# A change to a kernel

A Trainium2 kernel in raw Bass. Each change is traced through the code before it is run; then its result is given, and at the end why.

## The inputs

From the reference program:

~~~python
kernel_name = 'mk_flamingo_gated_d2_seqx_r4_8584e7'
~~~

The reference program's inputs, by name, type and shape:

~~~text
x: float32 [8, 256, 512]
ctx_2048: float32 [8, 256, 512]
g_xattn: float32 [2]
g_ffn: float32 [2]
L0_xattn_Wi: float32 [1536, 16]
L0_xattn_bi: float32 [16]
L0_xattn_Wf: float32 [1536, 16]
L0_xattn_bf: float32 [16]
L0_xattn_ln_scale: float32 [512]
L0_ffn_w1: float32 [2048, 512]
L0_ffn_w2: float32 [2048, 512]
L0_ffn_w3: float32 [512, 2048]
L1_xattn_Wq: float32 [512, 2048]
L1_xattn_Wk: float32 [512, 512]
L1_xattn_Wv: float32 [512, 512]
L1_xattn_Wo: float32 [2048, 512]
L1_xattn_q_norm_w: float32 [128]
L1_xattn_k_norm_w: float32 [128]
L1_ffn_pweight: float32 [512, 512, 4]
L1_ffn_nweight: float32 [512, 512, 4]
L1_ffn_exps: float32 [4]
L1_ffn_bexps: float32 [4]
L1_ffn_mask_weight: float32 [4]
L1_ffn_scale: float32 [1]
L1_ffn_pbias: float32 [512, 4]
L1_ffn_nbias: float32 [512, 4]
L1_ffn_biasscale: float32 [1]
~~~

## The kernel

This version passes the check below. Parts that the changes do not touch are left out, as marked.

~~~python
from contextlib import ExitStack, contextmanager
import concourse.bass as bass
from concourse import mybir
DT = mybir.dt
F32, F32R, BF16 = DT.float32, DT.float32r, DT.bfloat16
ALU = mybir.AluOpType
ACT = mybir.ActivationFunctionType
AX = mybir.AxisListType
P = 128
B, S, E = 8, 256, 512
TPB = S // P
NT = B * TPB
EC = E // P
# ... lines 14 to 30 left out
class Core:
    def __init__(self, nc, ctx, t):
        self.nc, self.ctx, self.t = nc, ctx, t
        self.ident = self.sb(ctx, "ident", [P, P], F32)
# ... lines 35 to 38 left out
        self.bank = [ctx.enter_context(nc.psum_tensor(f"bank{i}", [P, 512], F32)) for i in range(8)]
# ... lines 40 to 62 left out
def constants(core):
    nc, t = core.nc, core.t
    with ExitStack() as ph:
# ... lines 66 to 73 left out
        def _(pool):
            pool.memset(core.ident[:], 0.0).then_inc(zeroed, 1)
# ... lines 76 to 79 left out
            for m in (core.ident, core.ident_bf):
# ... lines 81 to 88 left out
NKV, HD = 4, 128
# ... lines 90 to 93 left out
def phase1_setup(core, ph, w):
    nc, t = core.nc, core.t
    with ExitStack() as st:
# ... lines 97 to 102 left out
        zeroed, padded, hi_done, lo_done, made = (core.sem(f"p1w_{n}") for n in ("zeroed", "padded", "hi", "lo", "made"))
# ... lines 104 to 148 left out
        def _(act):
            act.wait_ge(padded, 2)
            act.activation(w["wg_hi"][:], wgp[:], ACT.Copy).then_inc(hi_done, 1)
            act.wait_ge(kl, 32)
            act.activation(w["wkv_hi"][:], wkv[:], ACT.Copy).then_inc(hi_done, 1)
def phase1(core, last_store=None):
    nc, t = core.nc, core.t
    with ExitStack() as ph:
        sb = lambda name, shape, dt=F32: core.sb(ph, name, shape, dt)
        w = {
# ... lines 159 to 163 left out
            "ms": sb("ms", [96, 2, S], BF16), "stack": sb("stack", [P, S]),
            "ones_row": sb("ones_row", [NH, S]), "v_aug": sb("v_aug", [P, 2, TPB, NH, VW]),
# ... lines 166 to 171 left out
        xT_hi, xT_lo, cT_hi, cT_lo = (sb(n, [P, 2, EC, S], F32R) for n in ("xT_hi", "xT_lo", "cT_hi", "cT_lo"))
        f_pre, n_abs, e_abs, l_abs, log_f, F, a_row, M_row, resid1, resid2 = (
            sb(n, [NH, S]) for n in ("f_pre", "n_abs", "e_abs", "l_abs", "log_f", "F_cum", "a_row", "M_row", "resid1", "resid2"))
        mid = sb("mid", [NH, S], BF16)
# ... lines 176 to 185 left out
        k_hat = sb("k_hat", [P, TPB, NKV, HD])
        k_ss, k_me, k_rs = (sb(n, [P, TPB * NKV]) for n in ("k_ss", "k_me", "k_rs"))
        kT_out = sb("kT_out", [P, NKV, S])
        v_out = sb("v_out", [P, TPB, E])
        ring = core.bank[0:2]
        small = core.bank[2]
        psE, psS, psH = core.bank[3:5], core.bank[5:7], core.bank[7]
        names = ("x_in ctx_in st chain pool_var pool_rstd xln_rdy tr hi lo gates g_abs g_exp g_ln ms_rdy stack_rdy "
                 "small_tr small_used en_rdy v_cp kv_mm kv_ev k_sq k_ms k_rs k_hat kt_tr kt_ev store E_mm D_rdy S_mm C_rdy "
# ... lines 195 to 199 left out
        def _(sp):
# ... lines 201 to 210 left out
            def store(b):
                sp.wait_ge(s["kt_ev"], 2 * (b + 1))
                sp.wait_ge(s["kv_ev"], 4 * (b + 1))
                fence(sp, s["sp_fence"])
                sp.dma_start(core.kT_d[bass.ds(b, 1), :, :].rearrange("a p n -> p (a n)"),
                             kT_out[:].rearrange("p a b -> p (a b)")).then_inc(s["store"], 16)
                sp.dma_start(core.v_d[bass.ds(b, 1), :, :].rearrange("a p n -> p (a n)"),
                             v_out[:].rearrange("p a b -> p (a b)")).then_inc(s["store"], 16)
                sp.wait_ge(s["store"], 32 * (b + 1))
                fence(sp, s["sp_fence"])
            load(0)
            def turn_i(i):
                load(i + 1)
                store(i)
# ... lines 225 to 227 left out
            store(B - 1)
        @block.vector
        def _(dve):
# ... lines 231 to 250 left out
            def lo_parts(b, p, fills):
                for f in fills:
                    dve.wait_ge(s["hi"], 4 * b + f + 1)
                    hi, lo = (xT_hi, xT_lo) if f < 2 else (cT_hi, cT_lo)
                    j = f % 2
                    dve.tensor_tensor(lo[:, p, :, j * P:(j + 1) * P], ring[f % 2][:].rearrange("p (c n) -> p c n", c=EC),
                                      hi[:, p, :, j * P:(j + 1) * P].bitcast(F32), ALU.subtract).then_inc(s["lo"], 1)
            def gate_rows(b, p):
                dve.wait_ge(s["gates"], b + 1)
                ch.link(dve.tensor_scalar(f_pre[:], small[32:32 + NH, 0:S], w["b_f"][32:32 + NH, :], None, ALU.add))
                dve.scalar_tensor_tensor(out=n_abs[:], in0=f_pre[:], scalar=-1.0, in1=f_pre[:], op0=ALU.mult,
                                         op1=ALU.min).then_inc(s["g_abs"], 1)
            def gate_scans(b, p):
                dve.wait_ge(s["g_ln"], b + 1)
                ch.link(dve.scalar_tensor_tensor(out=log_f[:], in0=f_pre[:], scalar=0.0, in1=l_abs[:], op0=ALU.min,
                                                 op1=ALU.subtract))
                ch.link(dve.tensor_tensor_scan(F[:], w["ones_row"][:], log_f[:], 0.0, ALU.mult, ALU.add))
                ch.link(dve.scalar_tensor_tensor(out=a_row[:], in0=small[0:NH, 0:S], scalar=w["b_i"][0:NH, :], in1=F[:],
                                                 op0=ALU.add, op1=ALU.subtract))
                ch.link(dve.tensor_tensor_scan(M_row[:], a_row[:], a_row[:], -3e38, ALU.max, ALU.max))
            def gate_parts(b, p):
                dve.wait_ge(s["small_tr"], b)
                dve.tensor_copy(w["stack"][0:NH, :], a_row[:])
                dve.scalar_tensor_tensor(out=w["stack"][32:32 + NH, :], in0=M_row[:], scalar=-1.0, in1=F[:], op0=ALU.mult,
                                         op1=ALU.subtract).then_inc(s["stack_rdy"], 1)
                ch.link(dve.tensor_scalar(w["ms"][0:NH, p, :], M_row[:], -1.0, None, ALU.mult))
                ch.link(dve.scalar_tensor_tensor(out=resid1[:], in0=M_row[:], scalar=-1.0, in1=w["ms"][0:NH, p, :],
                                                 op0=ALU.mult, op1=ALU.subtract))
                ch.link(dve.tensor_copy(mid[:], resid1[:]))
                dve.tensor_copy(w["ms"][32:32 + NH, p, :], mid[:])
                dve.tensor_tensor(w["ms"][64:64 + NH, p, :], resid1[:], mid[:], ALU.subtract).then_inc(s["ms_rdy"], 1)
            def key_stats(b, p):
                dve.wait_ge(s["k_sq"], b + 1)
                ch.link(dve.tensor_reduce(k_ss[:], k_sq[:].rearrange("p t n d -> p (t n) d"), AX.X, ALU.add))
                dve.tensor_scalar(k_me[:], k_ss[:], 1.0 / HD, RMS_EPS, ALU.mult, ALU.add).then_inc(s["k_ms"], 1)
            def weighted(b, p, h):
                dve.wait_ge(s["S_mm"], NH * b + h + 1)
                dve.wait_ge(s["D_rdy"], NH * b + h + 1)
                if h >= 2:
                    dve.wait_ge(s["CV_mm"], NH * b + h - 1)
                else:
                    dve.wait_ge(s["CV_mm"], NH * b)
                dve.scalar_tensor_tensor(out=C[:, h % 2, :], in0=psS[h % 2][:, 0:BLK], scalar=DH ** -0.5, in1=D[:, h % 2, :],
                                         op0=ALU.mult, op1=ALU.mult).then_inc(s["C_rdy"], 1)
            def head_norm(b, p):
                h4 = h_raw[:, p, :, :, :].rearrange("p t h d -> p (t h) d")
                dve.wait_ge(s["h_ev"], 4 * (b + 1))
                dve.wait_ge(s["e_n"], b + 1)
                hc.link(dve.scalar_tensor_tensor(out=n_abs_s[:], in0=h4[:, :, DH], scalar=-1.0, in1=h4[:, :, DH],
                                                 op0=ALU.mult, op1=ALU.max))
                hc.link(dve.scalar_tensor_tensor(out=n_den[:], in0=n_abs_s[:], scalar=MLSTM_EPS,
                                                 in1=e_norm_eps[:, p, :, :].rearrange("p t h -> p (t h)"), op0=ALU.add, op1=ALU.max))
                hc.link(dve.reciprocal(n_inv[:], n_den[:]))
                dve.wait_ge(s["h_out"], b)
                hc.link(dve.tensor_tensor(h_n[:], h4[:, :, 0:DH], n_inv[:].unsqueeze(2).to_broadcast([P, TPB * NH, DH]),
                                          ALU.mult))
                hc.link(dve.tensor_reduce(h_mu[:], h_n[:], AX.X, ALU.add))
                dve.scalar_tensor_tensor(out=h_n[:], in0=h_mu[:].unsqueeze(2).to_broadcast([P, TPB * NH, DH]), scalar=-1.0 / DH,
                                         in1=h_n[:], op0=ALU.mult, op1=ALU.add).then_inc(s["h_cent"], 1)
            def head_var(b, p):
                dve.wait_ge(s["h_sq"], b + 1)
                hc.link(dve.tensor_reduce(h_ss[:], h_sq[:], AX.X, ALU.add))
                dve.tensor_scalar(h_ve[:], h_ss[:], 1.0 / DH, MLSTM_EPS, ALU.mult, ALU.add).then_inc(s["h_var"], 1)
            def heads(b, p, nxt, prev):
                if prev is not None:
                    hc.start(NHC * prev)
                if nxt is not None:
                    ch.start(NCH * nxt)
                for h in range(NH):
                    if nxt is not None:
                        if h == 0:
                            layer_norm(nxt, 1 - p)
                        if h == 1:
                            normalised(nxt, 1 - p)
                        if h == 2:
# ... lines 326 to 343 stand in the diff
            layer_norm(0, 0)
            normalised(0, 0)
            lo_parts(0, 0, range(4))
            gate_rows(0, 0)
            gate_scans(0, 0)
            gate_parts(0, 0)
            key_stats(0, 0)
            assert ch.n == NCH, ch.n
            def turn_i(i):
                heads(2 * i + 1, 1, 2 * i + 2, 2 * i)
                heads(2 * i + 2, 0, 2 * i + 3, 2 * i + 1)
            heads(0, 0, 1, None)
            turn_i(0)
            with dve.Fori(1, B // 2 - 1) as i:
                turn_i(i)
            heads(B - 1, 1, None, B - 2)
            hc.start(NHC * (B - 1))
            head_norm(B - 1, 1)
            head_var(B - 1, 1)
            assert hc.n == NHC, hc.n
        @block.gpsimd
        def _(pool):
            def proj_a(b, p):
                pool.wait_ge(s["pool_var"], b + 1)
                pool.tensor_tensor(rstd[:], veps[:], core.neg_half[:, 0:TPB], ALU.pow).then_inc(s["pool_rstd"], 1)
            def value_copy(b, p):
                pool.wait_ge(s["ctx_in"], 16 * (b + 1))
                if not (isinstance(b, int) and b < 2):
                    pool.wait_ge(s["CV_mm"], NH * (b - 1))
                fence(pool, s["pool_fence"])
                pool.tensor_copy(w["v_aug"][:, p, :, :, 0:DH], ctx_in[:].rearrange("p t (h d) -> p t h d", h=NH)).then_inc(s["v_cp"], 1)
            def proj_b(b, p):
                pool.wait_ge(s["kv_ev"], 4 * b + 2)
                pool.tensor_tensor(k_sq[:], k_raw[:], k_raw[:], ALU.mult).then_inc(s["k_sq"], 1)
                pool.wait_ge(s["en_rdy"], b + 1)
                fence(pool, s["pool_fence"])
                pool.tensor_scalar(e_norm_eps[:, p, :, :], e_norm[:, p, :, :], MLSTM_EPS, None, ALU.add).then_inc(s["e_n"], 1)
                pool.wait_ge(s["k_ms"], b + 1)
                pool.tensor_tensor(k_rs[:], k_me[:], core.neg_half[:, 0:TPB * NKV], ALU.pow).then_inc(s["k_rs"], 1)
                pool.wait_ge(s["k_rs"], 2 * b + 1)
                pool.wait_ge(s["kt_tr"], 2 * b)
                kf = k_hat[:].rearrange("p t n d -> p (t n) d")
                pool.tensor_tensor(kf, k_raw[:].rearrange("p t n d -> p (t n) d"),
                                   k_rs[:].unsqueeze(2).to_broadcast([P, TPB * NKV, HD]), ALU.mult).then_inc(s["k_rs"], 1)
                pool.wait_ge(s["k_rs"], 2 * b + 2)
                pool.tensor_tensor(kf, kf, w["w_qk"][:].unsqueeze(1).to_broadcast([P, TPB * NKV, HD]),
                                   ALU.mult).then_inc(s["k_hat"], 1)
            def head_square(b):
                pool.wait_ge(s["h_cent"], b + 1)
                pool.tensor_tensor(h_sq[:], h_n[:], h_n[:], ALU.mult).then_inc(s["h_sq"], 1)
            def epilogue(b):
                pool.wait_ge(s["h_var"], b + 1)
                pool.tensor_tensor(h_rs[:], h_ve[:], neg_half32, ALU.pow).then_inc(s["h_cent2"], 1)
                pool.wait_ge(s["h_cent2"], 3 * b + 1)
                pool.tensor_tensor(h_n[:], h_n[:], h_rs[:].unsqueeze(2).to_broadcast([P, TPB * NH, DH]), ALU.mult).then_inc(s["h_cent2"], 1)
                pool.wait_ge(s["h_cent2"], 3 * b + 2)
                hx = h_n[:].rearrange("p (t h) d -> p t (h d)", t=TPB)
                pool.tensor_tensor(hx, hx, w["ln_g"][:].unsqueeze(1).to_broadcast([P, TPB, E]), ALU.mult).then_inc(s["h_cent2"], 1)
                pool.wait_ge(s["h_cent2"], 3 * b + 3)
                xs = core.x[:, bass.ds(TPB * b, TPB), :]
                pool.tensor_tensor(xs, xs, hx, ALU.add).then_inc(s["h_out"], 1)
            s["h_cent2"] = core.sem("p1_h_scaled")
            neg_half32 = core.neg_half[:, 0:1].to_broadcast([P, TPB * NH])
            def project(b, p, prev):
                proj_a(b, p)
                value_copy(b, p)
                if prev is not None:
                    head_square(prev)
                proj_b(b, p)
                if prev is not None:
                    epilogue(prev)
            def turn_i(i):
                project(2 * i + 2, 0, 2 * i)
                project(2 * i + 3, 1, 2 * i + 1)
            project(0, 0, None)
            project(1, 1, None)
            turn_i(0)
            with pool.Fori(1, B // 2 - 1) as i:
                turn_i(i)
            for b in (B - 2, B - 1):
                head_square(b)
                epilogue(b)
        @block.scalar
        def _(act):
            def hi_parts(b, p, fills):
                for f in fills:
                    act.wait_ge(s["tr"], 4 * b + f + 1)
                    hi = xT_hi if f < 2 else cT_hi
                    j = f % 2
                    act.activation(hi[:, p, :, j * P:(j + 1) * P], ring[f % 2][:].rearrange("p (c n) -> p c n", c=EC),
                                   ACT.Copy).then_inc(s["hi"], 1)
            def gate_log(b, p):
                act.wait_ge(s["g_abs"], b + 1)
                act.activation(e_abs[:], n_abs[:], ACT.Exp).then_inc(s["g_exp"], 1)
                act.wait_ge(s["g_exp"], b + 1)
                act.activation(l_abs[:], e_abs[:], ACT.Ln, bias=1.0).then_inc(s["g_ln"], 1)
            def kv_copy(b, p, fills):
                for f in fills:
                    act.wait_ge(s["kv_mm"], 4 * b + f + 1)
                    if f == 0:
                        act.wait_ge(s["k_hat"], b)
                    if f == 2:
                        act.wait_ge(s["store"], 32 * b)
                    dst = k_raw[:, f, :, :].rearrange("p n d -> p (n d)") if f < 2 else v_out[:, f - 2, :]
                    act.activation(dst, ring[f % 2][:], ACT.Copy).then_inc(s["kv_ev"], 1)
            def small_copy(b, p):
                act.wait_ge(s["small_tr"], b + 1)
                v = small[:, 256:512].rearrange("p (t n) -> p t n", t=TPB)
                act.activation(aT[:, p, :, :], v[:, :, 0:NH], ACT.Copy).then_inc(s["small_used"], 1)
# ... lines 453 to 465 stand in the diff
                    act.wait_ge(s["small_used"], b + 1)
                if h >= 2:
                    act.wait_ge(s["C_rdy"], NH * b + h - 1)
                else:
                    act.wait_ge(s["C_rdy"], NH * b)
                act.activation(D[:, h % 2, 0:S], psE[h % 2][:, 0:S], ACT.Exp, bias=aT[:, p, 0, h:h + 1])
                act.activation(D[:, h % 2, S:BLK], psE[h % 2][:, S:BLK], ACT.Exp, bias=aT[:, p, 1, h:h + 1]).then_inc(s["D_rdy"], 1)
            def h_copy(b, p, g):
                act.wait_ge(s["CV_mm"], NH * b + 4 * (g + 1))
                if g == 0 and not (isinstance(b, int) and b < 2):
                    act.wait_ge(s["h_cent"], b - 1)
                act.activation(h_raw[:, p, :, 4 * g:4 * g + 4, :],
# ... lines 478 to 498 stand in the diff
                h_copy(b, p, 3)
            hi_parts(0, 0, range(4))
# ... lines 501 to 507 stand in the diff
            turn_i(0)
            with act.Fori(1, B // 2 - 1) as i:
                turn_i(i)
            heads(B - 2, 0, B - 1)
            heads(B - 1, 1, None)
        @block.tensor
        def _(pe):
            def turn(b, p, fills):
                for f in fills:
                    if f < 2:
                        pe.wait_ge(s["kt_ev"], 2 * b)
                    else:
                        pe.wait_ge(s["lo"], 4 * b + f - 1)
                    if f == 0:
                        pe.wait_ge(s["xln_rdy"], b + 1)
                    if f == 2:
                        pe.wait_ge(s["ctx_in"], 16 * (b + 1))
                    src = xln if f < 2 else ctx_in
# ... lines 526 to 566 stand in the diff
                    pe.wait_ge(s["ms_rdy"], b + 1)
                pe.wait_ge(s["D_rdy"], NH * b + max(h - 1, 0))
                ms = w["ms"]
                pe.matmul(e[:, 0:S], w["sel"][:, h, :], ms[:, p, :], start=True, stop=True)
                pe.matmul(e[:, 0:P], core.ident_bf[:], w["mask"][:], start=False, stop=True, skip_group_check=True)
                pe.matmul(e[:, S:BLK], w["sel"][:, h, :], ms[:, p, P:S], start=True, stop=True, skip_group_check=True)
                pe.matmul(e[:, S:BLK], core.ident_bf[:], w["mask"][:], start=False, stop=True, skip_group_check=True).then_inc(s["E_mm"], 1)
                pe.wait_ge(s["C_rdy"], NH * b + max(h - 1, 0))
                c, r = h // 4, slice(32 * (h % 4), 32 * (h % 4) + 32)
                three(q[:, 0:S], [((cT_hi[r, p, c, 0:P], cT_lo[r, p, c, 0:P]), (xT_hi[r, p, c, :], xT_lo[r, p, c, :]))])
                three(q[:, S:BLK], [((cT_hi[r, p, c, P:S], cT_lo[r, p, c, P:S]), (xT_hi[r, p, c, P:S], xT_lo[r, p, c, P:S]))]
                      ).then_inc(s["S_mm"], 1)
            def values(b, p, h):
                pe.wait_ge(s["C_rdy"], NH * b + h + 1)
                if h % 4 == 0:
                    pe.wait_ge(s["h_ev"], 4 * b + h // 4)
                o = h % 4 * VW
                va = w["v_aug"]
                pe.matmul(psH[:, o:o + VW], C[:, h % 2, 0:P], va[:, p, 0, h, :], start=True, stop=True)
                o += 4 * VW
                pe.matmul(psH[:, o:o + VW], C[:, h % 2, P:S], va[:, p, 0, h, :], start=True, stop=False)
                pe.matmul(psH[:, o:o + VW], C[:, h % 2, S:BLK], va[:, p, 1, h, :], start=False, stop=True).then_inc(s["CV_mm"], 1)
# ... lines 589 to 607 stand in the diff
                values(b, p, NH - 1)
            turn(0, 0, range(4))
            gates(0, 0)
# ... lines 611 to 617 stand in the diff
            turn_i(0)
            with pe.Fori(1, B // 2 - 1) as i:
                turn_i(i)
            heads(B - 2, 0, B - 1)
            heads(B - 1, 1, None)
FF = 2048
FC = FF // P
SL = 512
NSL = FF // SL
def phase2_weights(core, w1T, w3T, w_scale):
    nc, t = core.nc, core.t
    with ExitStack() as st:
        win = [core.sb(st, f"w_in{g}", [P, FC, E], F32) for g in range(3)]
        asum = core.sb(st, "w_asum", [P, 4], F32)
        mean, inv = core.sb(st, "w_mean", [P, 4], F32), core.sb(st, "w_inv", [P, 4], F32)
        loaded = [core.sem(f"p2w_loaded{g}") for g in range(3)]
        summed, total, scaled, clipped, turned, ev_act, ev_dve, chain = (
            core.sem("p2w_" + n) for n in ("summed", "total", "scaled", "clipped", "turned", "ev_act", "ev_dve", "chain"))
        block = st.enter_context(nc.Block())
        ring = core.bank[0:4]
        FILLS = 3 * FC
        def w3_view(g):
            return win[g][:].rearrange("p a b -> p (a b)").rearrange("p (o f) -> p o f", o=EC)
        def evac(f):
            src = ring[f % 4][:].rearrange("p (c n) -> p c n", c=EC)
            g, r = f // FC, f % FC
            if g < 2:
                return w1T[:, :, g * FF + r * P:g * FF + (r + 1) * P], src
            return w3T[:, 4 * (r % 4):4 * (r % 4) + 4, (r // 4) * P:(r // 4 + 1) * P], src
        @block.sync
        def _(sp):
            for g, name in enumerate(("L0_ffn_w1", "L0_ffn_w2")):
                sp.dma_start(win[g][:], t[name].rearrange("(r p) e -> p r e", p=P)).then_inc(loaded[g], 16)
            sp.dma_start(w3_view(2), t["L0_ffn_w3"].rearrange("(r p) f -> p r f", p=P)).then_inc(loaded[2], 16)
        @block.vector
        def _(dve):
            ch = Chain(dve, chain)
            for g in range(3):
                dve.wait_ge(loaded[g], 16)
                dve.tensor_reduce(asum[:, g:g + 1], flat(win[g][:]), AX.X, ALU.add, apply_absolute_value=True).then_inc(summed, 1)
            dve.wait_ge(total, 1)
            ch.link(dve.tensor_scalar(mean[:, 0:3], core.bank[7][:, 0:3], 1.0 / (FF * E), QEPS, ALU.mult, ALU.max))
            ch.link(dve.reciprocal(inv[:, 0:3], mean[:, 0:3]))
            dve.tensor_scalar(w_scale[:, 0:3], mean[:, 0:3], 1.0 / QMAX, None, ALU.mult)
            for g in range(3):
                for q in range(4):
                    v = flat(win[g][:])[:, q * 2048:(q + 1) * 2048]
                    ch.link(dve.tensor_scalar(v, v, inv[:, g:g + 1], 1.0, ALU.mult, ALU.min))
                    dve.tensor_scalar(v, v, -1.0, ROUND, ALU.max, ALU.add).then_inc(clipped, 1)
                for f in range(g * FC, (g + 1) * FC):
                    if f % 2:
                        dve.wait_ge(turned, f + 1)
                        dve.tensor_scalar(*evac(f), -ROUND, None, ALU.add).then_inc(ev_dve, 1)
        @block.scalar
        def _(act):
            for f in range(0, FILLS, 2):
                act.wait_ge(turned, f + 1)
                out, src = evac(f)
                act.activation(out, src, ACT.Copy, bias=-ROUND).then_inc(ev_act, 1)
        @block.tensor
        def _(pe):
            pe.wait_ge(summed, 3)
            pe.matmul(core.bank[7][:, 0:3], core.ones[:], asum[:, 0:3], start=True, stop=True).then_inc(total, 1)
            for f in range(FILLS):
                g, r = f // FC, f % FC
                if f >= 4:
                    pe.wait_ge(ev_dve if f % 2 else ev_act, (f - 4) // 2 + 1)
                pe.wait_ge(clipped, 4 * g + (r // 4 if g < 2 else r // 4) + 1)
                for c in range(4):
                    src = win[g][:, r, c * P:(c + 1) * P] if g < 2 else w3_view(2)[:, r // 4, (4 * (r % 4) + c) * P:(4 * (r % 4) + c + 1) * P]
                    mm = pe.transpose(ring[f % 4][:, c * P:(c + 1) * P], src, core.ident[:])
                mm.then_inc(turned, 1)
def phase2(core):
    nc, t = core.nc, core.t
    with ExitStack() as ph:
# ... lines 693 to 709 left out
        psA, psB, ring, psO, psX = core.bank[0:4:2], core.bank[1:4:2], core.bank[4:6], core.bank[6], core.bank[7]
# ... lines 711 to 727 left out
        def _(dve):
# ... lines 729 to 776 left out
            def h_evac(n, fills):
                for f in fills:
                    dve.wait_ge(s["h_tr"], 4 * n + f + 1)
                    dve.tensor_scalar(hT[:, 4 * f:4 * f + 4, :], ring[f % 2][:].rearrange("p (c n) -> p c n", c=4), -ROUND, None,
# ... lines 781 to 785 left out
            def body(n, p, prev, nxt):
                if prev is not None:
# ... lines 788 to 790 left out
                if prev is not None:
                    h_evac(prev, (2, 3))
                product(n, p, 2)
                if nxt is not None:
                    norm(nxt, 1 - p)
                product(n, p, 3)
                if nxt is not None:
                    scale(nxt, 1 - p)
                    x_evac(nxt, 1 - p)
                if prev is not None:
# ... lines 801 to 836 left out
        def _(act):
            def y_round(n):
                act.wait_ge(s["cq"], n + 1)
                act.wait_ge(s["x_tr"], n)
                act.activation(y[:], xc[:], ACT.Copy, scale=cq[:], bias=ROUND).then_inc(s["y"], 1)
# ... lines 842 to 853 left out
            def h_round(n, p, q):
                act.wait_ge(s["c3"], n + 1)
                v = h[:, p, q * SL:(q + 1) * SL]
                act.activation(v, v, ACT.Copy, scale=c3[:], bias=ROUND).then_inc(s["yh"], 1)
            def h_evac(n, fills):
                for f in fills:
                    act.wait_ge(s["h_tr"], 4 * n + f + 1)
                    act.activation(hT[:, 4 * f:4 * f + 4, :], ring[f % 2][:].rearrange("p (c n) -> p c n", c=4), ACT.Copy,
                                   bias=-ROUND).then_inc(s["ev_act"], 1)
            def body(n, p, prev, nxt):
                silu(n, p, 0)
                if prev is not None:
# ... lines 866 to 868 left out
                if prev is not None:
# ... lines 870 to 878 left out
                if nxt is not None:
# ... lines 880 to 893 left out
        def _(pe):
            def x_turn(n, p):
                pe.wait_ge(s["y"], n + 1)
                pe.wait_ge(s["x_ev"], n)
                for c in range(EC):
                    mm = pe.transpose(psX[:, c * P:(c + 1) * P], y[:, c * P:(c + 1) * P], core.ident[:])
                mm.then_inc(s["x_tr"], 1)
            def up(n, p, k):
# ... lines 902 to 907 left out
                for c in range(EC):
                    mm = pe.matmul(psA[k % 2][:], xqT[:, p, c, :], w1T[:, c, k * SL:(k + 1) * SL], start=(c == 0), stop=(c == EC - 1))
                mm.then_inc(s["a_mm"], 1)
# ... lines 911 to 914 left out
                for c in range(EC):
                    mm = pe.matmul(psB[k % 2][:], xqT[:, p, c, :], w1T[:, c, FF + k * SL:FF + (k + 1) * SL], start=(c == 0),
                                   stop=(c == EC - 1))
                mm.then_inc(s["b_mm"], 1)
            def h_turn(n, p):
                for f in range(4):
# ... lines 921 to 926 left out
                    for c in range(4):
                        mm = pe.transpose(ring[f % 2][:, c * P:(c + 1) * P], h[:, p, (4 * f + c) * P:(4 * f + c + 1) * P], core.ident[:])
                    mm.then_inc(s["h_tr"], 1)
            def down(n):
# ... lines 931 to 933 left out
                for c in range(FC):
                    mm = pe.matmul(psO[:], hT[:, c, :], w3T[:, c, :], start=(c == 0), stop=(c == FC - 1))
                mm.then_inc(s["o_mm"], 1)
            def body(n, p, prev, nxt):
                up(n, p, 0)
                up(n, p, 1)
                if prev is not None:
# ... lines 941 to 943 left out
                if nxt is not None:
                    x_turn(nxt, 1 - p)
                if prev is not None:
# ... lines 947 to 959 left out
GH = QH // NKV
U = TPB * NKV
GD = GH * HD
def phase3_weights(core, wq_hi, wq_lo, wo_hi, wo_lo):
    nc, t = core.nc, core.t
    with ExitStack() as st:
# ... lines 966 to 982 left out
        def _(act):
            for g in range(2):
                act.wait_ge(loaded, 16 * (g + 1))
                for src, hi, _ in parts(g):
                    act.activation(hi, src, ACT.Copy).then_inc(hi_s, 1)
        @block.vector
        def _(dve):
            k = 0
            for g in range(2):
                dve.wait_ge(loaded, 16 * (g + 1))
                for src, hi, lo in parts(g):
                    k += 1
                    dve.wait_ge(hi_s, k)
                    dve.tensor_tensor(lo, src, hi.bitcast(F32), ALU.subtract).then_inc(lo_s, 1)
def phase3(core):
    nc, t = core.nc, core.t
    with ExitStack() as ph:
# ... lines 1000 to 1008 left out
        k_in, v_in = sb("k_in", [P, NKV, S]), sb("v_in", [P, TPB, NKV, HD])
        k_hi, k_lo = (sb(n, [P, NKV, S], F32R) for n in ("k_hi", "k_lo"))
# ... lines 1011 to 1016 left out
        pr = sb("pr", [P, GH, S])
# ... lines 1018 to 1032 left out
        def _(sp):
# ... lines 1034 to 1046 left out
            def store(n, p):
# ... lines 1048 to 1055 left out
            def turn_b(b):
                load_kv(b + 1)
                store(2 * b, 0)
                load_x(2 * b + 2, 0)
                store(2 * b + 1, 1)
# ... lines 1061 to 1064 left out
            store(NT - 2, 0)
            store(NT - 1, 1)
        @block.vector
        def _(dve):
# ... lines 1069 to 1124 left out
            def unit(b, k, last, first=False):
# ... lines 1126 to 1130 left out
                if not (first and k == 0) and k % NKV == 0:
# ... lines 1132 to 1166 left out
        def _(pool):
# ... lines 1168 to 1179 left out
            def scale_probs(u):
                pool.wait_ge(s["rden"], u + 1)
                pool.tensor_tensor(pr[:], pr[:], rden[:].unsqueeze(2).to_broadcast([P, GH, S]), ALU.mult).then_inc(s["norm"], 1)
# ... lines 1183 to 1209 left out
        def _(act):
            def x_high(n):
                act.wait_ge(s["x_tr"], n + 1)
                act.activation(xT_hi[:], psT[:].rearrange("p (c n) -> p c n", c=EC), ACT.Copy).then_inc(s["x_hi"], 1)
            def kv_high(b, g):
# ... lines 1215 to 1218 left out
                act.activation(k_hi[:, g, :], k_in[:, g, :], ACT.Copy).then_inc(s["kv_hi"], 1)
                if not (isinstance(b, int) and b < 1):
                    act.wait_ge(s["o_mm"], U * (b - 1) + NKV + g + 1)
                act.activation(v_hi[:, :, g, :], v_in[:, :, g, :], ACT.Copy).then_inc(s["kv_hi"], 1)
            def q_copy(u):
# ... lines 1224 to 1226 left out
                act.activation(flat(q_raw[:]), psQ[:], ACT.Copy).then_inc(s["q_raw"], 1)
            def q_high(u):
                act.wait_ge(s["q_tr"], u + 1)
                act.wait_ge(s["s_mm"], 2 * u)
                act.activation(qT_hi[:], psT[:].rearrange("p (h n) -> p h n", h=GH), ACT.Copy).then_inc(s["q_hi"], 1)
            def exps(u, p):
# ... lines 1233 to 1235 left out
                for h in range(GH):
                    last = act.activation(pr[:, h, :], psS[h // 2][:, (h % 2) * S:(h % 2 + 1) * S], ACT.Exp,
                                          bias=nbias[:, h:h + 1], scale=q_scale[:, p, h:h + 1], accum_out=den[:, h:h + 1])
                last.then_inc(s["exp"], 1)
            def p_high(u):
                for j in range(TPB):
# ... lines 1242 to 1244 left out
                    act.activation(pT_hi[:, j, :], psP[j][:], ACT.Copy).then_inc(s["p_hi"], 1)
            def o_high(u):
                act.wait_ge(s["o_mm"], u + 1)
                act.wait_ge(s["g_mm"], u)
                act.activation(flat(oT_hi[:]), psO[:], ACT.Copy).then_inc(s["o_hi"], 1)
# ... lines 1250 to 1281 left out
        def _(pe):
            def three(out, pairs, start=True, stop=True):
                n, k = len(pairs) * 3, 0
                for (lh, ll), (rh, rl) in pairs:
                    for a_, b_ in ((lh, rh), (lh, rl), (ll, rh)):
                        mm = pe.matmul(out, a_, b_, start=(start and k == 0), stop=(stop and k == n - 1))
                        k += 1
                return mm
            def x_turn(n, q_before):
                pe.wait_ge(s["xln"], n + 1)
                pe.wait_ge(s["q_lo"], q_before)
                for c in range(EC):
                    mm = pe.transpose(psT[:, c * P:(c + 1) * P], xln[:, c * P:(c + 1) * P], core.ident[:])
                mm.then_inc(s["x_tr"], 1)
            def q_project(u, n, g):
                pe.wait_ge(s["x_lo"], n + 1)
                pe.wait_ge(s["q_raw"], u)
                pairs = [((xT_hi[:, c, :], xT_lo[:, c, :]), (wq_hi[:, c, g * GD:(g + 1) * GD], wq_lo[:, c, g * GD:(g + 1) * GD]))
                         for c in range(EC)]
                three(psQ[:], pairs).then_inc(s["q_mm"], 1)
            def q_turn(u, x_before):
# ... lines 1303 to 1305 left out
                for h in range(GH):
                    mm = pe.transpose(psT[:, h * P:(h + 1) * P], q_raw[:, h, :], core.ident[:])
                mm.then_inc(s["q_tr"], 1)
            def scores(u, b, g):
# ... lines 1310 to 1312 left out
                for j in range(2):
                    for h in (2 * j, 2 * j + 1):
                        mm = three(psS[j][:, (h % 2) * S:(h % 2 + 1) * S],
                                   [((qT_hi[:, h, :], qT_lo[:, h, :]), (k_hi[:, g, :], k_lo[:, g, :]))])
                    mm.then_inc(s["s_mm"], 1)
            def p_turn(u):
                pe.wait_ge(s["norm"], u + 1)
                pe.wait_ge(s["p_lo"], 2 * u)
                for j in range(TPB):
                    for h in range(GH):
                        mm = pe.transpose(psP[j][:, h * P:(h + 1) * P], pr[:, h, j * P:(j + 1) * P], core.ident[:])
                    mm.then_inc(s["p_tr"], 1)
            def attend(u, b, g):
# ... lines 1326 to 1328 left out
                pairs = [((v_hi[:, j, g, :], v_lo[:, j, g, :]), (pT_hi[:, j, :], pT_lo[:, j, :])) for j in range(TPB)]
                three(psO[:], pairs).then_inc(s["o_mm"], 1)
            def out_project(u, n, g):
# ... lines 1332 to 1334 left out
                pairs = [((oT_hi[:, h, :], oT_lo[:, h, :]), (wo_hi[:, GH * g + h, :], wo_lo[:, GH * g + h, :])) for h in range(GH)]
                mm = three(psY[:], pairs, start=(g == 0), stop=(g == NKV - 1))
                mm.then_inc(s["g_mm"], 1)
            def unit(b, k, last, first=False):
# ... lines 1339 to 1343 left out
                if not (first and k == 0):
# ... lines 1345 to 1369 left out
def phase4(core, out):
    nc, t = core.nc, core.t
    with ExitStack() as ph:
# ... lines 1373 to 1375 left out
        with ExitStack() as st:
# ... lines 1377 to 1382 left out
            load_p, load_n, load_v, load_b, th, cfs, dchain, summed, turned, hi_s, lo_s, sg = (
                core.sem("p4w_" + n) for n in ("load_p", "load_n", "load_v", "load_b", "tanh", "coef", "chain", "summed", "turned", "hi", "lo", "sign"))
# ... lines 1385 to 1397 left out
            def _(act):
# ... lines 1399 to 1406 left out
                for f in range(EC):
                    act.wait_ge(turned, f + 1)
                    act.activation(w_hi[:, :, f * P:(f + 1) * P], core.bank[f][:].rearrange("p (c n) -> p c n", c=EC), ACT.Copy).then_inc(hi_s, 1)
# ... lines 1410 to 1440 left out
            def _(pe):
                for f in range(EC):
                    pe.wait_ge(summed, f + 1)
                    for c in range(EC):
                        mm = pe.transpose(core.bank[f][:, c * P:(c + 1) * P], wsum[:, f, c * P:(c + 1) * P], core.ident[:])
                    mm.then_inc(turned, 1)
# ... lines 1447 to 1450 left out
        names = ["x_in0", "x_in1", "x_out0", "x_out1"] + "bn fence fence_dve veps rstd xln x_b tr hi lo y_mm y".split()
# ... lines 1452 to 1454 left out
        def _(sp):
            def store(i, p):
# ... lines 1457 to 1462 left out
            def turn_i(i):
# ... lines 1464 to 1468 left out
                for p in range(2):
                    store(i, p)
# ... lines 1471 to 1473 left out
            for p in range(2):
                store(NT // 2 - 1, p)
# ... lines 1476 to 1478 left out
        def _(dve):
# ... lines 1480 to 1492 left out
            def low(i, p):
                n = 2 * i + p
                dve.wait_ge(s["hi"], n + 1)
                dve.tensor_tensor(xT_lo[:, p, :, :], psT[p][:].rearrange("p (c n) -> p c n", c=EC),
                                  xT_hi[:, p, :, :].bitcast(F32), ALU.subtract).then_inc(s["lo"], 1)
# ... lines 1498 to 1504 left out
            def pair(i, nxt):
                for p in range(2):
                    low(i, p)
                if nxt is not None:
# ... lines 1509 to 1536 left out
        def _(act):
            def turn_i(i):
                for p in range(2):
# ... lines 1540 to 1542 left out
                    act.activation(xT_hi[:, p, :, :], psT[p][:].rearrange("p (c n) -> p c n", c=EC), ACT.Copy).then_inc(s["hi"], 1)
# ... lines 1544 to 1547 left out
        def _(pe):
            def turn(i, p):
                n = 2 * i + p
                pe.wait_ge(s["xln"], n + 1)
                pe.wait_ge(s["lo"], 2 * i)
                for c in range(EC):
                    mm = pe.transpose(psT[p][:, c * P:(c + 1) * P], xln[:, p, c * P:(c + 1) * P], core.ident[:])
                mm.then_inc(s["tr"], 1)
            def product(i, p):
                n = 2 * i + p
                pe.wait_ge(s["lo"], n + 1)
                pe.wait_ge(s["y"], 2 * i)
                k = 0
                for c in range(EC):
                    for a_, b_ in ((xT_hi, w_hi), (xT_hi, w_lo), (xT_lo, w_hi)):
                        mm = pe.matmul(psY[p][:], a_[:, p, c, :], b_[:, c, :], start=(k == 0), stop=(k == 3 * EC - 1))
                        k += 1
                mm.then_inc(s["y_mm"], 1)
            turn(0, 0)
            turn(0, 1)
            def turn_i(i):
                for p in range(2):
                    product(i, p)
                for p in range(2):
                    turn(i + 1, p)
# ... lines 1573 to 1586 left out
def build(nc, shapes, upto=4):
    t = {n: nc.dram_tensor(f"in_{n}", list(s), F32, kind="ExternalInput").ap() for n, s in shapes.items()}
    y = nc.dram_tensor("out_y", [B, S, E], F32, kind="ExternalOutput").ap()
    out = y.rearrange("b (t p) e -> (b t) p e", p=P)
    with ExitStack() as ctx:
        core = Core(nc, ctx, t)
        core.kT_d = nc.dram_tensor("kT_scratch", [B, P, NKV * S], F32).ap()
        core.v_d = nc.dram_tensor("v_scratch", [B, P, TPB * E], F32).ap()
        core.x_d = nc.dram_tensor("x_scratch", [NT, P, E], F32).ap()
        core.x3_d = nc.dram_tensor("x3_scratch", [NT, P, E], F32).ap()
# ... lines 1597 to 1634 left out
~~~

## The check

Each version is built for the chip and then run in the instruction-level simulator with its race detector on. The run must end, and the outputs must be finite and agree with the reference within bounds. A version can fail by a data race, a semaphore race, a deadlock, NaN or inf, wrong values, a read of memory that it has not written, or a refusal by the build. The simulator fills memory that was never written with NaN and refuses most reads of bytes that still belong to an earlier tile. The race detector takes semaphore waits and drains, with what follows from them, as order. Queue order serves between TensorE's matmuls and transposes, except in the row-tile case below; on another engine it does not order a compute instruction's write after an earlier compute instruction's read, whatever the distance. It also counts as data races, when nothing orders them, two engines on one PSUM bank and 32-partition quadrant, reads included; two matmuls from different row tiles of one tiling mode into one bank and quadrant; and two Pool instructions in which different Q7 cores both read or both write the same 16 partitions, the cores being counted from each operand's start partition. A wait on an engine's compute instruction covers its earlier compute instructions. Most reads of SBUF or PSUM bytes last written under another tensor's name are refused, padding included.

## Change 1, to the kernel above

~~~diff
--- before.py
+++ after.py
@@ -326,18 +326,18 @@
                             lo_parts(nxt, 1 - p, (0, 1))
                         if h == 3:
                             lo_parts(nxt, 1 - p, (2, 3))
-                        if h == 5:
+                        if h == 6:
                             gate_rows(nxt, 1 - p)
-                        if h == 6:
+                        if h == 7:
                             gate_scans(nxt, 1 - p)
-                        if h == 7:
+                        if h == 8:
                             gate_parts(nxt, 1 - p)
-                        if h == 9:
+                        if h == 11:
                             key_stats(nxt, 1 - p)
                     if prev is not None:
                         if h == 4:
                             head_norm(prev, 1 - p)
-                        if h == 8:
+                        if h == 9:
                             head_var(prev, 1 - p)
                     weighted(b, p, h)
             ch.start(0)
@@ -453,13 +453,12 @@
                 if not (isinstance(b, int) and b < 2):
                     act.wait_ge(s["h_cent"], b - 1)
                 act.activation(e_norm[:, p, :, :], v[:, :, 32:32 + NH], ACT.Exp).then_inc(s["en_rdy"], 1)
-            def kT_copy(b, p):
-                for f in range(2):
-                    act.wait_ge(s["kt_tr"], 2 * b + f + 1)
-                    if f == 0:
-                        act.wait_ge(s["store"], 32 * b)
-                    act.activation(kT_out[:, :, f * P:(f + 1) * P], ring[f % 2][:].rearrange("p (n t) -> p n t", n=NKV),
-                                   ACT.Copy).then_inc(s["kt_ev"], 1)
+            def kT_copy(b, p, f):
+                act.wait_ge(s["kt_tr"], 2 * b + f + 1)
+                if f == 0:
+                    act.wait_ge(s["store"], 32 * b)
+                act.activation(kT_out[:, :, f * P:(f + 1) * P], ring[f % 2][:].rearrange("p (n t) -> p n t", n=NKV),
+                               ACT.Copy).then_inc(s["kt_ev"], 1)
             def decay(b, p, h):
                 act.wait_ge(s["E_mm"], NH * b + h + 1)
                 if h == 0:
@@ -478,21 +477,22 @@
                                psH[:, 0:TPB * 4 * VW].rearrange("p (t h d) -> p t h d", t=TPB, h=4), ACT.Copy).then_inc(s["h_ev"], 1)
             def heads(b, p, nxt):
                 for h in range(NH):
+                    if h in (1, 2):
+                        kT_copy(b, p, h - 1)
                     if nxt is not None:
                         if h == 2:
                             hi_parts(nxt, 1 - p, (0, 1))
                         if h == 3:
                             hi_parts(nxt, 1 - p, (2, 3))
-                        if h == 5:
+                        if h == 6:
                             gate_log(nxt, 1 - p)
-                        if h == 6:
-                            kv_copy(nxt, 1 - p, (0, 1))
-                        if h == 9:
-                            kv_copy(nxt, 1 - p, (2, 3))
-                        if h == 11:
+                        if h in (8, 9):
+                            kv_copy(nxt, 1 - p, (h - 8,))
+                        if h == 12:
                             small_copy(nxt, 1 - p)
-                        if h == 14:
-                            kT_copy(nxt, 1 - p)
+                            kv_copy(nxt, 1 - p, (2,))
+                        if h == 15:
+                            kv_copy(nxt, 1 - p, (3,))
                     decay(b, p, h)
                     if h >= 5 and h % 4 == 1:
                         h_copy(b, p, h // 4 - 1)
@@ -501,7 +501,6 @@
             gate_log(0, 0)
             kv_copy(0, 0, range(4))
             small_copy(0, 0)
-            kT_copy(0, 0)
             def turn_i(i):
                 heads(2 * i, 0, 2 * i + 1)
                 heads(2 * i + 1, 1, 2 * i + 2)
@@ -526,41 +525,44 @@
                     for c in range(EC):
                         mm = pe.transpose(ring[f % 2][:, c * P:(c + 1) * P], src[:, f % 2, c * P:(c + 1) * P], core.ident[:])
                     mm.then_inc(s["tr"], 1)
-            def three(out, pairs):
-                n = len(pairs) * 3
-                k = 0
-                for (lh, ll), (rh, rl) in pairs:
-                    for a_, b_ in ((lh, rh), (lh, rl), (ll, rh)):
-                        mm = pe.matmul(out, a_, b_, start=(k == 0), stop=(k == n - 1))
-                        k += 1
+            def three(out, pairs, first=0, end=None):
+                passes = [ab for (lh, ll), (rh, rl) in pairs for ab in ((lh, rh), (lh, rl), (ll, rh))]
+                for k in range(first, len(passes) if end is None else end):
+                    mm = pe.matmul(out, *passes[k], start=(k == 0), stop=(k == len(passes) - 1))
                 return mm
-            def gates(b, p):
-                pe.wait_ge(s["lo"], 4 * b + 4)
-                pe.wait_ge(s["en_rdy"], b)
+            GATE_PASSES, KV_PASSES = 3 * 2 * EC, 3 * EC
+            def gates(b, p, first=0, end=GATE_PASSES):
+                if first == 0:
+                    pe.wait_ge(s["lo"], 4 * b + 4)
+                    pe.wait_ge(s["en_rdy"], b)
                 pairs = [((w["wg_hi"][:, c, :], w["wg_lo"][:, c, :]), (xT_hi[:, p, c, :], xT_lo[:, p, c, :])) for c in range(EC)]
                 pairs += [((w["wg_hi"][:, EC + c, :], w["wg_lo"][:, EC + c, :]), (cT_hi[:, p, c, :], cT_lo[:, p, c, :])) for c in range(EC)]
-                three(small[:, 0:S], pairs).then_inc(s["gates"], 1)
-            def kv(b, p, f):
+                mm = three(small[:, 0:S], pairs, first, end)
+                if end == GATE_PASSES:
+                    mm.then_inc(s["gates"], 1)
+            def kv(b, p, f, first=0, end=KV_PASSES):
                 g, j = f // 2, f % 2
-                if f >= 2:
-                    pe.wait_ge(s["kv_ev"], 4 * b + f - 1)
-                else:
-                    pe.wait_ge(s["lo"], 4 * b + 3 + f)
+                if first == 0:
+                    if f >= 2:
+                        pe.wait_ge(s["kv_ev"], 4 * b + f - 1)
+                    else:
+                        pe.wait_ge(s["lo"], 4 * b + 3 + f)
                 pairs = [((cT_hi[:, p, c, j * P:(j + 1) * P], cT_lo[:, p, c, j * P:(j + 1) * P]),
                           (w["wkv_hi"][:, g, c, :], w["wkv_lo"][:, g, c, :])) for c in range(EC)]
-                three(ring[f % 2][:], pairs).then_inc(s["kv_mm"], 1)
+                mm = three(ring[f % 2][:], pairs, first, end)
+                if end == KV_PASSES:
+                    mm.then_inc(s["kv_mm"], 1)
             def small_turn(b, p):
                 pe.wait_ge(s["stack_rdy"], b + 1)
                 for j in range(TPB):
                     mm = pe.transpose(small[:, 256 + P * j:256 + P * (j + 1)], w["stack"][:, j * P:(j + 1) * P], core.ident[:])
                 mm.then_inc(s["small_tr"], 1)
-            def key_turn(b, p):
+            def key_turn(b, p, f):
                 pe.wait_ge(s["k_hat"], b + 1)
-                for f in range(2):
-                    pe.wait_ge(s["kv_ev"], 4 * b + 3 + f)
-                    for n in range(NKV):
-                        mm = pe.transpose(ring[f][:, n * P:(n + 1) * P], k_hat[:, f, n, :], core.ident[:])
-                    mm.then_inc(s["kt_tr"], 1)
+                pe.wait_ge(s["kv_ev"], 4 * b + 3 + f)
+                for n in range(NKV):
+                    mm = pe.transpose(ring[f][:, n * P:(n + 1) * P], k_hat[:, f, n, :], core.ident[:])
+                mm.then_inc(s["kt_tr"], 1)
             def scores(b, p, h):
                 e, q = psE[h % 2], psS[h % 2]
                 if h == 0:
@@ -589,19 +591,24 @@
             def heads(b, p, nxt):
                 pe.wait_ge(s["v_cp"], b + 1)
                 for h in range(NH):
+                    if h < 2:
+                        key_turn(b, p, h)
                     if nxt is not None:
-                        if h == 2:
-                            turn(nxt, 1 - p, (0, 1))
-                        if h == 3:
-                            turn(nxt, 1 - p, (2, 3))
-                        if h == 4:
-                            gates(nxt, 1 - p)
-                        if 5 <= h < 9:
-                            kv(nxt, 1 - p, h - 5)
-                        if h == 10:
+                        if h in (2, 3):
+                            turn(nxt, 1 - p, (2 * h - 4, 2 * h - 3))
+                        if h in (4, 5):
+                            gates(nxt, 1 - p, GATE_PASSES // 2 * (h - 4), GATE_PASSES // 2 * (h - 3))
+                        if h == 6:
+                            kv(nxt, 1 - p, 0, 0, 8)
+                        if h == 7:
+                            kv(nxt, 1 - p, 0, 8, KV_PASSES)
+                            kv(nxt, 1 - p, 1, 0, 4)
+                        if h == 8:
+                            kv(nxt, 1 - p, 1, 4, KV_PASSES)
+                        if 9 <= h < 15:
+                            kv(nxt, 1 - p, 2 + (h - 9) // 3, 4 * ((h - 9) % 3), 4 * ((h - 9) % 3 + 1))
+                        if h == 11:
                             small_turn(nxt, 1 - p)
-                        if h == 13:
-                            key_turn(nxt, 1 - p)
                     scores(b, p, h)
                     if h >= 1:
                         values(b, p, h - 1)
@@ -611,7 +618,6 @@
             for f in range(4):
                 kv(0, 0, f)
             small_turn(0, 0)
-            key_turn(0, 0)
             def turn_i(i):
                 heads(2 * i, 0, 2 * i + 1)
                 heads(2 * i + 1, 1, 2 * i + 2)
~~~

### Trace

1. Hunks in order.
- DVE `heads`: gate_rows, gate_scans, gate_parts, key_stats move to h = 6, 7, 8, 11; head_var to 9. Touches `small` (bank 2), stack, ms, k_ss.
- ACT `kT_copy` takes one f; ring banks 0 and 1, kT_out, `kt_ev`.
- ACT `heads`: kT_copy(b) at h = 1, 2; gate_log at 6; kv_copy f = 0..3 at 8, 9, 12, 15; small_copy at 12. The prologue kT_copy is gone.
- PE: `three`, `gates`, `kv` take pass ranges; `key_turn` takes f.
- PE `heads`: key_turn(b) at h = 0, 1; gates halves at 4, 5; kv pieces at 6 to 14; small_turn at 11. The prologue key_turn is gone.

2. Do the pass ranges cover each group once? Gates has 8 pairs of 3 passes = 24, and GATE_PASSES = 3*2*4 = 24: h=4 runs 0..12, h=5 runs 12..24. Each kv has 4*3 = 12. f=0: 0..8 at h=6, 8..12 at h=7. f=1: 0..4 at h=7, 4..12 at h=8. f=2: h=9, 10, 11 give 0..4, 4..8, 8..12. f=3: the same at h=12, 13, 14. `start` is true only at k=0, `stop` only at the last pass, and the increment fires only at the full end. The prologue and `scores` use the defaults, which give full ranges. One increment per group remains.

3. Can another matmul break an open group? A `first_mm` clears has_written bits of its whole 2 KiB bank, as the Trainium skill's PSUM page states. While gates is open in bank 2 (h=4 to 5), PE writes banks 3 to 7 only. small_turn writes bank 2 at h=11, after gates has closed. The open kv groups in bank 0 (h=6-7, 9-11) and bank 1 (h=7-8, 12-14) meet only banks 2 to 7. In h=7 the f=0 group closes before f=1 opens in the other bank. No clear lands inside a group. The K=32 row-tile products write only psS, so kv and gates share no bank with them.

4. Ring reuse, with nxt = b+1. key_turn(b,0) writes bank 0 after `kv_ev` 4b+3, the copy of kv f=2; key_turn(b,1) writes bank 1 after 4b+4. turn(nxt, 0/1) waits `kt_ev` 2*nxt = 2b+2, both kT copies of b. kv(nxt,0) waits `lo` 4nxt+3, meaning fill 2 was read by ACT and DVE; kv(nxt,1) waits 4nxt+4. f=2 waits `kv_ev` 4nxt+1 and f=3 waits 4nxt+2. Later pieces need no wait because their bank has been held since the first piece.

5. Bank 2. gates waits `en_rdy` nxt = b+1, the last read of small_copy(b). DVE reads rows in gate_rows and gate_scans after `gates`; small_turn waits `stack_rdy`, incremented after both. small_copy waits `small_tr`. PE, DVE and ACT accesses are a chain.

6. SBUF reuse. kT_copy(b,0) waits `store` 32b, so batch b-1's kT_out has left; f=1 follows that wait on ACT. kv_copy(nxt,(2,)) waits `store` 32(b+1), so v_out of b has left; f=3 at h=15 follows it. k_raw: f=0 waits `k_hat` b+1, after both Pool reads. Pool overwrites k_hat for nxt after `kt_tr` 2*nxt = 2b+2, both key turns of b. xT_hi/cT_hi[1-p]: ACT waits on `tr` of nxt, which PE issues after all scores of b-1.

7. Same-engine writes after reads. DVE ms[1-p] at h=8: PE's reads ended in heads(b-1), and weighted(b,0) waited on `S_mm` of b, which is later. resid1 and mid: the previous readers precede `ms_rdy`, on which scores(b,0) waited. a_row, F, M_row: their reads precede `stack_rdy`, then small_turn, then gates, then `g_abs` and `g_ln`. aT[1-p]: the ACT reads end by `D_rdy` 16b, which PE waits for in scores(b,0), before small_turn. k_ss and k_me pass through Pool's `k_sq`, issued after Pool had waited for `k_ms` of b. The order of links within ch and within hc is unchanged, so their counts stand.

8. Does the new schedule deadlock? Start, b=0: key_turn(0,0) needs `k_hat` 1: Pool proj_b(0) needs kv_ev 2, en_rdy 1, k_ms 1, all from the prologues of ACT and DVE, and `kt_tr` 0. PE scores(0) follows. ACT h=1 needs kt_tr 1 (PE h=0) and store 0. ACT h=2 needs kt_tr 2 (PE h=1), and gives kt_ev 2 before it asks for `tr`; PE h=2 needs just that.

9. Middle trip, h=4 on. gates ends at PE h=5; DVE h=6 gives g_abs, ACT h=6 gives g_ln, DVE h=7 scans, h=8 gives stack_rdy, PE h=11 turns. kv_mm 4nxt+1 comes at PE h=7, ACT copies at h=8, and PE h=9 waits for it. kv_mm 4nxt+2 at PE h=8, ACT h=9; PE h=12 waits for it. Values(8) at PE h=9 needs h_ev 4b+2: ACT h=9 needs kv_mm 4nxt+2 and E_mm of head 9, both issued earlier. Values(12) at PE h=13 needs ACT h=13, behind small_copy and kv_copy f=2 at h=12: small_tr and kv_mm 4nxt+3 both come at PE h=11.

10. Pool and DVE. Pool: head_square(prev) needs DVE h=4; k_sq needs ACT h=9; e_norm_eps needs ACT h=12; k_ms needs DVE h=11, which needs only k_sq. head_var at DVE h=9 needs `h_sq`, issued before proj_b. k_hat nxt+1 thus needs nothing of heads(nxt), where PE h=0 asks for it. kv_ev 4nxt+3 and +4 come at ACT h=12 and 15.

11. SP: could store(b), now later, close a cycle? It waits kt_ev 2(b+1), given at ACT h=2 of heads(b), and must finish by ACT h=12. load(b+1) stands before it and follows store(b-1), which needs ACT h=2 of heads(b-1). DVE h=0 of heads(b) needs that load: one batch of distance, no cycle. load(2) follows store(0), and is needed in heads(1). The body of `load` is left out, so its own waits cannot be checked; being behind a later store only makes it later.

12. Last trip: heads(B-1) has nxt None, yet key_turn and kT_copy stand outside that test, so kt_ev reaches 16 and store(7) runs. k_hat 8 comes from project(7). No turn remains on either queue.

13. The riskiest access is kT_copy/key_turn of b in the ring just before turn(nxt); `pe.wait_ge(s["kt_ev"], 2 * b)` in turn closes it, and `kv_ev` 4b+3+f closes the other side. No fault was found; a pass is forecast, with the left-out load waits as the residual risk.

Verdict before the run: it passes the check (chance of passing: 88 in 100).

### Result

The version passed the check.

## Why change 1 passed

A near version deadlocked:

~~~text
DeadlockException: Deadlock detected!
simulate(): machine quiescent with 11 timeline(s) still parked — deadlock:
  Core 0: ACT waits for PE, PE waits for ACT.
  The program has branches, so an instruction said to be still to come may never run.
  Core 0: ACT is stuck at I-1543 (Activation, kernel.py:433): p1_tr (Sem119) is 4 and must be >= 5. PE I-2407 (Matmult, kernel.py:526) would add 1, but comes 4 instructions after I-2403, where PE is stuck; 19 more instructions would add to it.
[cut]
~~~

From that version to this one:

~~~diff
--- before.py
+++ after.py
@@ -478,4 +478,6 @@
             def heads(b, p, nxt):
                 for h in range(NH):
+                    if h in (1, 2):
+                        kT_copy(b, p, h - 1)
                     if nxt is not None:
                         if h == 2:
@@ -492,6 +494,4 @@
                         if h == 15:
                             kv_copy(nxt, 1 - p, (3,))
-                    if h in (1, 2):
-                        kT_copy(b, p, h - 1)
                     decay(b, p, h)
                     if h >= 5 and h % 4 == 1:
~~~

The easiest place to break is ACT at h = 2 of `heads`. Two calls meet there. `kT_copy(b, p, 1)` makes the second `kt_ev` increment of batch b. `hi_parts(nxt, 1 - p, (0, 1))` waits for `tr` 4*nxt+1. On PE that increment comes from `turn`, whose fills 0 and 1 first run `pe.wait_ge(s["kt_ev"], 2 * b)`, called with nxt, so 2b+2. ACT is one in-order queue, so `if h in (1, 2): kT_copy(b, p, h - 1)` has to stand ahead of the nxt block, as it does here. Its own wait, `kt_tr` 2b+2, is met by `key_turn` at PE h = 1, before PE reaches `turn` at h = 2.

The near version differs only in having those two lines after the nxt block. With b = 0 and nxt = 1, ACT parks in `hi_parts` at `tr` >= 5 while `tr` is 4, the four prologue fills. `kt_ev` is 1, because `kT_copy(0, 0, 1)` is queued behind that wait. PE needs 2. The message names the ACT wait on `p1_tr` and PE stuck at I-2403, 4 instructions before I-2407. That I-2403 is the `kt_ev` wait is likely, since the message does not name its semaphore. The rule, a cycle of waits across in-order queues, follows from the code and the message.

The trace in hindsight. The forecast was right. Step 8 decided it: ACT h=2 "gives kt_ev 2 before it asks for `tr`; PE h=2 needs just that". This is exactly the order whose reversal deadlocks in the near version. One detail of step 7 is false: not all reads of M_row precede `stack_rdy`. In `gate_parts` the writes of `ms` rows 0 to NH and of `resid1` read M_row after the instruction that increments it. Those reads precede `ms_rdy`, on which `scores(b, p, 0)` waits before the `S_mm` increment that `weighted(b, p, 0)` waits for, so the rewrite in `gate_scans` at h = 7 is still ordered. The recounts agree: 24 gate passes in halves of 12, 12 passes per kv fill, `kt_ev` 16 at the end. Step 13 names the ring hand-over as the riskiest access and cites the right PE wait, but leaves the ACT order to step 8. Step 11 rested on the left-out body of `load`; the pass settles that its waits close no cycle in this version in the simulator. The chip was not run.

To carry over. When a copy is moved across a loop turn so that it shares a step with the next batch's work, check on its own queue that it stands before any wait whose producer on the other engine first waits for that copy's increment.
